# A change to a kernel

A Trainium2 kernel in raw Bass. Each change is traced through the code before it is run; then its result is given, and at the end why.

## The inputs

From the reference program:

~~~python
kernel_name = 'mk_early_fusion_embed_d1_tok_img2048_r4_3ef0eb'
~~~

The reference program's inputs, by name, type and shape:

~~~text
x: float32 [4, 128, 64, 2]
x_txt: int32 [4, 512]
L0_tok_log_dt: float32 [128, 2]
L0_tok_Lambda: float32 [64, 2]
L0_txt_emb_table: float32 [50257, 128]
L0_txt_conv_w: float32 [128, 128, 3]
L0_txt_conv_b: float32 [128]
L0_txt_spos0: float32 [128, 128]
L0_txt_spos1: float32 [128, 128]
L0_attn_q_weight: float32 [512, 512]
L0_attn_k_weight: float32 [512, 512]
L0_attn_v_weight: float32 [512, 512]
L0_attn_o_weight: float32 [512, 512]
L0_attn_q_bias: float32 [512]
L0_attn_k_bias: float32 [512]
L0_attn_v_bias: float32 [512]
L0_attn_o_bias: float32 [512]
L0_ffn_gate_w: float32 [8, 512]
L0_ffn_gate_b: float32 [8]
L0_ffn_w1: float32 [8, 1024, 512]
L0_ffn_b1: float32 [8, 1024]
L0_ffn_w2: float32 [8, 512, 512]
L0_ffn_b2: float32 [8, 512]
~~~

## The kernel

This version passes the check below. Parts that the changes do not touch are left out, as marked.

~~~python
from contextlib import ExitStack
import numpy as np
import concourse.bass as bass
from concourse import mybir
P = 128
F32 = mybir.dt.float32
BF16 = mybir.dt.bfloat16
I32 = mybir.dt.int32
U32 = mybir.dt.uint32
ALU = mybir.AluOpType
ACT = mybir.ActivationFunctionType
AX = mybir.AxisListType
B, H_SSM, N_SSM, L = 4, 128, 64, 512
D_EMB = 128
COMPS = 5
T = COMPS * P
TOK = B * T
TILES = TOK // P
HEADS, HD = 32, 16
CHUNK = 64
NCH = TOK // CHUNK
IT = L // P
EXP_N, TOPK = 8, 2
# ... lines 24 to 26 left out
STEPS_J, STEPS_I = 32, 16
# ... lines 28 to 31 left out
        self.eng, self.sem, self.n = eng, sem, 0
# ... lines 33 to 67 left out
def early_fusion_kernel(nc, a, out):
    ctx = ExitStack()
    with ctx:
# ... lines 71 to 87 left out
        ident = sb("ident", [P, P])
        identb = sb("identb", [P, P], BF16)
        ones = sb("ones", [P, P])
        hs = sb("hs", [P, TILES, L])
# ... lines 92 to 94 left out
        mv = sb("mv", [P, TILES, 2])
# ... lines 96 to 134 left out
        def load_o(sp):
            rows = a["o_wT"].rearrange("(i p) o -> p i o", p=P)
            for k in range(2):
                sp.dma_start(wTo[k], rows[:, k * IT // 2:(k + 1) * IT // 2]).then_inc(s_oin, 16)
# ... lines 139 to 160 left out
EARLY = B - 1
LATE_COLS = T * HEADS // P
def build_rows(nc, a, g):
    ident, identb, ones, hs, wTq, sw, swrow = (g[n] for n in ("ident", "identb", "ones", "hs", "wTq", "sw", "swrow"))
    mv = g["mv"]
    ctx = ExitStack()
    with ctx:
        def sb(name, shape, dt=F32):
            return ctx.enter_context(nc.sbuf_tensor(name, shape, dt))
        def sem(name):
            return nc.alloc_semaphore(name=name)
# ... lines 172 to 215 left out
        ps = [ctx.enter_context(nc.psum_tensor(f"p1_{i}", [P, 512], F32)) for i in range(8)]
# ... lines 217 to 221 left out
        s_smin, s_exp, s_share, s_sel = (sem(n) for n in ("softmax_maxima", "softmax_exps", "softmax_shares", "softmax_ready"))
# ... lines 223 to 232 left out
        BLOCKS = (slice(0, STEPS_J), slice(STEPS_J, STEPS_J + STEPS_I), slice(STEPS_J + STEPS_I, TRIG))
# ... lines 234 to 238 left out
        def _(sp):
# ... lines 240 to 242 left out
            for half in range(2):
                rows = slice(half * N_SSM, (half + 1) * N_SSM)
                sp.dma_start(lam[rows, :], a["L0_tok_Lambda"]).then_inc(s_ssmin, 16)
                sp.dma_start(Wc[rows], a["xT"].rearrange("r n c h -> n r c h")).then_inc(s_ssmin, 16)
# ... lines 247 to 262 left out
        def _(act):
# ... lines 264 to 291 left out
            def softmax_shares(k):
                act.wait_ge(s_share, k + 1)
                act.wait_ge(s_exp, NT * (k + 1))
                for t in range(NT):
                    act.activation(sel[:, t], sel[:, t], ACT.Copy, scale=share[:, k, t:t + 1]).then_inc(s_sel, 1)
# ... lines 297 to 299 left out
            act.activation(em[:, 0], z2[:, 0], ACT.Tanh, scale=0.5).then_inc(s_zf, 1)
# ... lines 301 to 329 left out
            for b in range(B):
                act.wait_ge(s_tp, 2 * B + b + 1)
                act.copy(hs[:, b * COMPS + 2], ps[4 + b][:]).then_inc(s_ev, 1)
            for b in range(B):
                act.wait_ge(s_tp, 3 * B + b + 1)
                act.activation(hs[:, b * COMPS + 3], ps[b][:], ACT.Identity, bias=convb[:]).then_inc(s_conv, 1)
# ... lines 336 to 342 left out
            for b in range(B):
                act.wait_ge(s_tp, 5 * B + b + 1)
                act.copy(hs[:, b * COMPS + 4], ps[b][:]).then_inc(s_ev, 1)
# ... lines 346 to 423 left out
        def _(dve):
# ... lines 425 to 443 left out
            def ssm_operands(q):
# ... lines 445 to 448 left out
                for part, dst in ((0, X1), (1, X2)):
                    cols = BLOCKS[1 + part]
# ... lines 451 to 457 left out
            dve.memset(ones[:], 1.0).then_inc(s_ones, 1)
# ... lines 459 to 471 left out
            turn = float(1 / (2 * np.pi))
# ... lines 473 to 487 left out
            dve.tensor_copy(identb[:], ident[:]).then_inc(s_ones, 1)
            for n in range(4):
# ... lines 490 to 492 left out
                dve.reciprocal(wrs[:, n], sw[:, n]).then_inc(s_wamax, 1)
# ... lines 494 to 540 left out
            dve.reciprocal(share[:, 0], total[:, 0]).then_inc(s_share, 1)
            ssm_angles(3)
            dve.wait_ge(s_wint, 4)
            for b in range(B):
                dve.wait_ge(s_ev, b + 1)
                dve.tensor_copy(hs[:, b * COMPS + 1], xT[:, b, 2:]).then_inc(s_rowx, 1)
# ... lines 547 to 564 left out
            dve.reciprocal(share[:, 1], total[:, 1]).then_inc(s_share, 1)
# ... lines 566 to 570 left out
            rows = hs[:].rearrange("p (c k) l -> p c k l", k=COMPS)[:, :, 0].rearrange("p c (i j) -> p c i j", i=STEPS_I)
# ... lines 572 to 579 left out
class Quantizer:
# ... lines 581 to 585 left out
        self.ident, self.ones, self.ps_t, self.ps_b = ident, ones, ps_t, ps_b
# ... lines 587 to 600 left out
    def tensor(self, pe, b):
        nb = self.NB
        pe.wait_ge(self.cmax_ready, b + 1)
        pe.transpose(self.ps_t[0:nb, 0:P], self.c1[:], self.ident[:]).then_inc(self.cmax_turned, 1)
        pe.wait_ge(self.tmax_ready, b + 1)
        pe.matmul(self.ps_b[:, 0:nb], self.ones[0:nb, :], self.diag[:], start=True, stop=True).then_inc(self.tmax_spread, 1)
    def gpsimd(self, pool, b, x):
# ... lines 608 to 610 left out
        pool.tensor_tensor(x3, x3, cb, ALU.subtract).then_inc(self.centred, 1)
    def vector(self, dve, chain, b, x, out, done):
# ... lines 613 to 633 left out
        dve.tensor_scalar(self.diag[:], self.ident[0:nb, 0:nb], self.tm[:], None, ALU.mult).then_inc(self.tmax_ready, 1)
# ... lines 635 to 653 left out
class GroupQuantizer:
    NB = T // CHUNK
    def __init__(self, nc, ctx, ident, ones, ps_t, ps_b, tag, batches, room=None):
        def sb(name, shape, dt=F32):
            return ctx.enter_context(nc.sbuf_tensor(f"{name}{tag}", shape, dt))
        def sem(name):
            return ctx.enter_context(nc.semaphore(f"{name}{tag}"))
        self.n = n = batches * self.NB
        self.ident, self.ones, self.ps_t, self.ps_b = ident, ones, ps_t, ps_b
# ... lines 663 to 673 left out
    def tensor(self, pe, k):
        n = self.n
        pe.wait_ge(self.cmax_ready, k + 1)
        pe.transpose(self.ps_t[0:n, 0:P], self.c1[:], self.ident[:]).then_inc(self.cmax_turned, 1)
        pe.wait_ge(self.tmax_ready, k + 1)
        pe.matmul(self.ps_b[:, 0:n], self.ones[0:n, :], self.diag[:], start=True, stop=True).then_inc(self.tmax_spread, 1)
    def columns(self, b):
        return slice(b * self.NB, (b + 1) * self.NB)
    def spread(self, ap):
        return ap.unsqueeze(3).broadcast_to([P, IT, self.NB, CHUNK])
# ... lines 684 to 693 left out
    def scales(self, dve, chain, k, ready):
# ... lines 695 to 706 left out
        dve.tensor_scalar(self.diag[:], self.ident[0:n, 0:n], self.tm[:], None, ALU.mult).then_inc(self.tmax_ready, 1)
# ... lines 708 to 739 left out
def project(nc, a, g):
    ident, ones, hs, wTq, sw, swrow = (g[n] for n in ("ident", "ones", "hs", "wTq", "sw", "swrow"))
    d_q, d_k, d_v, mv = g["d_q"], g["d_k"], g["d_v"], g["mv"]
    NB = Quantizer.NB
    ctx = ExitStack()
    with ctx:
        def sb(name, shape, dt=F32):
            return ctx.enter_context(nc.sbuf_tensor(name, shape, dt))
        def sem(name):
            return ctx.enter_context(nc.semaphore(name))
        xT = sb("xT2", [P, B, IT, T])
        qF = sb("qF2", [P, B, IT, T], BF16)
        xn = sb("xn", [P, 2, COMPS, L])
# ... lines 753 to 758 left out
        sd = sb("sd", [P, TILES])
# ... lines 760 to 766 left out
        ps = ctx.enter_context(nc.psum_tensor("p2", [P, 8, 512], F32))
# ... lines 768 to 771 left out
        s_var, s_std, s_xn, s_turn, s_xT = (sem(n) for n in ("variances", "deviations", "normed", "turned", "normed_turned"))
        s_q = sem("quantized")
        s_bmm, s_bt, s_btt, s_BT = (sem(n) for n in ("bias_products", "bias_rows", "bias_turned", "bias_columns"))
# ... lines 775 to 817 left out
        def _(act):
            act.wait_ge(s_var, 1)
            act.activation(sd[:], mv[:, :, 1], ACT.Sqrt).then_inc(s_std, 1)
            for r in range(TILES):
                b, c = divmod(r, COMPS)
                act.wait_ge(s_turn, r + 1)
# ... lines 824 to 834 left out
            for half in range(2):
                rows = slice(half * CHUNK, (half + 1) * CHUNK)
                act.copy(gtok[rows], g[rows, :, half]).then_inc(s_gtok, 1)
# ... lines 838 to 849 left out
        def _(pool):
# ... lines 851 to 855 left out
            def lo(k):
                pool.wait_ge(s_mid, k + 1)
                pool.tensor_tensor(parts[:, k % D, 2], r1[:, k % D], parts[:, k % D, 1], ALU.subtract).then_inc(s_lo[1], 1)
            for k in range(NQ):
# ... lines 860 to 862 left out
                pool.tensor_tensor(r1[:, k % D], y[:, k % D], parts[:, k % D, 0], ALU.subtract).then_inc(s_r1, 1)
# ... lines 864 to 867 left out
        def _(pe):
            for r in range(TILES):
                b, c = divmod(r, COMPS)
                pe.wait_ge(s_xn, r + 1)
# ... lines 872 to 875 left out
                mm.then_inc(s_turn, 1)
# ... lines 877 to 883 left out
            for n in range(2):
                pe.wait_ge(s_bt, n + 1)
# ... lines 886 to 888 left out
            for k, (w, o, b) in enumerate(QK):
                bank = 2 * (k % 2)
                if k < 2:
                    pe.wait_ge(s_q, B)
                    pe.wait_ge(s_bt, 3)
# ... lines 894 to 910 left out
        def _(dve):
# ... lines 912 to 918 left out
            dve.tensor_scalar(mv[:, :, 1], mv[:, :, 1], EPS_LN, None, ALU.add).then_inc(s_var, 1)
            dve.wait_ge(s_std, 1)
            chain(dve.reciprocal(sd[:], sd[:]))
            for r in range(TILES):
                b, c = divmod(r, COMPS)
                if b >= 2 and c == 0:
                    dve.wait_ge(s_turn, (b - 1) * COMPS)
                dve.tensor_scalar(xn[:, b % 2, c], hs[:, r], mv[:, r, 0:1], sd[:, r:r + 1],
                                  ALU.subtract, ALU.mult).then_inc(s_xn, 1)
# ... lines 928 to 940 left out
            for n in range(3):
                dve.wait_ge(s_bmm, n + 1)
                dve.tensor_tensor(Bt[:, n], bias[:, n], ps[0:NCH, n], ALU.subtract).then_inc(s_bt, 1)
# ... lines 944 to 950 left out
            def lo(k):
                dve.wait_ge(s_mid, k + 1)
                dve.tensor_tensor(parts[:, k % D, 2], r1[:, k % D], parts[:, k % D, 1], ALU.subtract).then_inc(s_lo[0], 1)
# ... lines 954 to 977 left out
def attend(nc, a, g):
    d_q, d_k, d_v, d_o, d_sum, ident, sums = (g[n] for n in ("d_q", "d_k", "d_v", "d_o", "d_sum", "ident", "sums"))
# ... lines 980 to 983 left out
    GH = 4
# ... lines 985 to 989 left out
    TURN = 4
# ... lines 991 to 1002 left out
    with ctx:
        def sb(name, shape, dt=F32):
            return ctx.enter_context(nc.sbuf_tensor(name, shape, dt))
        def sem(name):
            return ctx.enter_context(nc.semaphore(name))
# ... lines 1008 to 1019 left out
        ps = ctx.enter_context(nc.psum_tensor("p3", [P, 8, 512], F32))
# ... lines 1021 to 1047 left out
        def _(sp):
            def load(i, c):
                n, u = num(i, c), c % R
                rows = n * (GH * HD)
                for at, (q_part, k_part) in enumerate(PARTS):
                    part_rows = slice(at * HD, (at + 1) * HD)
                    for dst, src, part in ((qs, d_q, q_part), (ks, d_k, k_part)):
                        sp.dma_start(dst[u][part_rows].rearrange("p h t -> p (h t)"),
                                     src[part, bass.ds(rows, GH * HD)].rearrange("(c h) t -> c (h t)", h=GH)
# ... lines 1057 to 1075 left out
            for c in range(1, R + 1):
# ... lines 1077 to 1081 left out
                if c == 2:
                    sp.wait_ge(s_rs, 2)
                    sp.dma_start(d_sum[0:EARLY * HEADS], sums[0:EARLY * HEADS]).then_inc(s_rout, 16)
                    for u in range(2):
                        sp.wait_ge(s_wst[u], 16 * 3 * EXP_N // 2)
# ... lines 1087 to 1102 left out
        def _(pool):
# ... lines 1104 to 1111 left out
            for n in range(3 * EXP_N):
# ... lines 1113 to 1120 left out
                pool.tensor_tensor(lo, wf[u], hi, ALU.subtract).then_inc(s_wsp, 1)
                pool.wait_ge(s_wsp, 2 * n + 2)
                pool.dma_start(d_w[e, :, k * WPART:(k + 1) * WPART], wsplit[u]).then_inc(s_wst[u], 16)
                if n + 2 < 3 * EXP_N:
# ... lines 1125 to 1129 left out
        def _(pe):
            def first_pass(i, c, slot, static=False, turn=TURN):
# ... lines 1132 to 1135 left out
                if slot == turn:
                    if static and c == 0:
                        pe.transpose(out[0:GH * KT, 0:P], ident[:, 0:GH * KT], ident[:]).then_inc(s_m, 1)
                        return
                    pe.wait_ge(s_nmr, num(i, c))
                    pe.transpose(out[0:GH * KT, 0:P], nm[(c - 1) % 2][:], ident[:]).then_inc(s_m, 1)
# ... lines 1142 to 1145 left out
                q = slice(qt * P, (qt + 1) * P)
# ... lines 1147 to 1153 left out
            def second_pass(i, c, s, static=False):
# ... lines 1155 to 1161 left out
                k = slice(kt * P, (kt + 1) * P)
# ... lines 1163 to 1169 left out
            def add_values(i, c, kt):
# ... lines 1171 to 1175 left out
                for at, n in PIECES:
                    for h in range(GH):
                        rows = slice(32 * h, 32 * h + 32)
                        col = 512 * h + at if at < 512 else 512 * GH + REST * h
                        mm = pe.matmul(pv[rows, at:at + n], vs[u][:, kt, rows], src[:, col:col + n],
                                       start=kt == 0, stop=kt == KT - 1, tile_position=(0, 32 * h))
                mm.then_inc(s_pv, 1)
            def group(i, c, static=False, following=2):
                ahead = [(c + 1, slot) for slot in range(LEAD, M1)] if following >= 1 else []
                ahead += [(c + 2, slot) for slot in range(LEAD)] if following >= 2 else []
                for s in range(U2):
                    for cc, slot in ahead[s * M1 // U2:(s + 1) * M1 // U2]:
                        first_pass(i, cc, slot)
                    if following == 1 and s == M1 - LEAD + 3:
                        first_pass(i, c + 2, 0, turn=0)
# ... lines 1191 to 1212 left out
        def _(dve):
            def turned(i, c, slot=TURN):
                dve.wait_ge(s_m, M1 * num(i, c) + slot + 1)
                dve.tensor_copy(nmT[(c - 1) % 2][:], ps[0:GH * KT, first_bank(c, slot), 0:P]).then_inc(s_mfree, 1)
            def maxima(i, c):
                u, base = c % 2, M1 * num(i, c)
                for slot in range(M1):
                    if slot == TURN:
                        turned(i, c)
# ... lines 1222 to 1237 left out
            for c in range(R):
                maxima(NI - 2, c)
                if c >= 2:
                    part = sums[0:EARLY * HEADS, (c - 2) * T // 2:(c - 1) * T // 2]
                    dve.wait_ge(s_sumin, 16)
                    dve.reciprocal(part, part).then_inc(s_rs, 1)
            for c in range(R):
                maxima(NI - 1, c)
            turned(NI - 1, R, slot=0)
# ... lines 1247 to 1287 left out
UNIT = 256
RING = 3
WPART = 2 * IT * L
COLS = (TOK * TOPK - EXP_N) // P + EXP_N
SINGLES = EXP_N + 1
DOUBLES = (COLS - SINGLES) // 2
UNITS = DOUBLES + SINGLES
PER_RING = COLS // SINGLES
# ... lines 1296 to 1301 left out
def places():
    unit, col, spare = [], [], []
    pairs, ones = 0, 2 * DOUBLES
    for n in range(UNITS):
        at = pairs if tiles_in(n) == 2 else ones
# ... lines 1307 to 1309 left out
        pairs, ones = (at + 2, ones) if tiles_in(n) == 2 else (pairs, at + 1)
    return tuple(np.array(x, np.float32) for x in (unit, col, spare))
def route(nc, a, g):
    ident, ones, hs, wTq, swrow = (g[n] for n in ("ident", "ones", "hs", "wTq", "swrow"))
# ... lines 1314 to 1325 left out
    with ctx:
        def sb(name, shape, dt=F32):
            return ctx.enter_context(nc.sbuf_tensor(name, shape, dt))
        def sem(name):
            return ctx.enter_context(nc.semaphore(name))
# ... lines 1331 to 1333 left out
        gw = sb("gw", [P, IT, EXP_N])
        gbias = sb("gbias", [P, EXP_N])
        no8_row = sb("no8_row", [P, EXP_N])
        tri, lane_no = (sums[:, n * P:(n + 1) * P] for n in range(2))
        unit_no = sb("unit_no", [1, UNITS])
        col_no = sb("col_no", [P, COLS])
        tile_no = sb("tile_no", [P, TILES])
        my_lane = sb("my_lane", [P, 1])
        no_row = sb("no_row", [P, COLS])
        col_spare = sb("col_spare", [P, COLS])
        prob = sb("prob", [P, TOPK * TILES])
        pparts = sb("pparts", [P, 3, TOPK * TILES], BF16)
        ot = sb("ot", [P, COMPS, L])
        xn = sb("xn4", [P, 2, COMPS, L])
        x2T = sb("x2T", [P, 2, IT, P])
        bst = sb("bst4", [P, COMPS, 6])
        mv = sb("mv4", [P, TILES, 2])
        sd = sb("sd4", [P, TILES])
        lg, M1, M2, wk, wk2 = (sb(n, [P, TILES, EXP_N]) for n in ("lg", "M1", "M2", "wk", "wk2"))
        m1, m2, ix = (sb(n, [P, TILES]) for n in ("m1", "m2", "ix"))
        e8 = [sb(f"e8_{n}", [P, EXP_N]) for n in range(5)]
        share8, incl8 = (sb(n, [P, 2, EXP_N]) for n in ("share8", "incl8"))
        ends8 = sb("ends8", [P, 2, EXP_N])
        loose = sb("loose", [P, 1])
        idf, empty = (x[:].rearrange("p t e -> p (t e)")[:, 0:COLS] for x in (M1, M2))
        prest = wk[:].rearrange("p t e -> p (t e)")[:, 0:TOPK * TILES]
        slf, slc = sb("slf", [P, 2, TILES]), sb("slc", [P, 2, TILES])
        NS = 5
        cmp = sb("cmp", [1, UNITS, 2 * EXP_N])
        ue, ub = sb("ue", [1, UNITS]), sb("ub", [1, UNITS])
        PAIRS = TOPK * TILES
        bits = xT[:].rearrange("p b i t -> p (b i t)").bitcast(BF16)
        lane_is = bits[:, 0:PAIRS * P].rearrange("p (n l) -> p n l", n=PAIRS)
        col_is = bits[:, PAIRS * P:PAIRS * (P + NS * COLS)].rearrange("p (n s c) -> p n s c", n=PAIRS, s=NS)
        ps = ctx.enter_context(nc.psum_tensor("p4", [P, 8, 512], F32))
        quant.ps_t, quant.ps_b = ps[:, 6], ps[:, 6, P:]
        last = GroupQuantizer(nc, ctx, ident, ones, ps[:, 6], ps[:, 6, P:], "_last", 1)
# ... lines 1371 to 1373 left out
        s_rin = sem("router_inputs_in")
        c_dve = sem("p4_dve_chain")
        s_scales = [sem(f"context_scales_ready{k}") for k in range(2)]
        s_scaled, s_gtok = [sem(f"context_scaled{b}") for b in range(B)], sem("context_token_scales_ready")
        s_q, s_bmm, s_bt, s_omm, s_o, s_h2 = (sem(n) for n in (
            "ctx_quantized", "o_bias_products", "o_bias_rows", "o_products", "o_rows", "residual_added"))
        s_bout, s_badd = [sem(f"o_bias_out{k}") for k in range(2)], [sem(f"o_bias_added{b}") for b in range(B)]
        s_var, s_std, s_xn, s_turn, s_x2T, s_lg = (sem(n) for n in (
            "variances4", "deviations4", "normed4", "turned4", "normed_turned4", "logits"))
# ... lines 1383 to 1391 stand in the diff
                sp.wait_ge(s_bt, k + 1)
                rows = d_bias[0:EARLY] if k == 0 else d_bias[EARLY:B]
                sp.dma_start(rows.rearrange("b c h l -> (b c h) l"), Bt[k][:]).then_inc(s_bout[k], 16)
            def put_residual(b):
                sp.wait_ge(s_h2, COMPS * (b + 1))
                sp.dma_start(d_acc[b * T:(b + 1) * T].rearrange("(c p) l -> p c l", p=P),
                             hs[:, b * COMPS:(b + 1) * COMPS]).then_inc(s_acc, 16)
            def put_normed(b):
                sp.wait_ge(s_xn, COMPS * (b + 1))
                sp.dma_start(d_x2[b * T:(b + 1) * T].rearrange("(c p) l -> p c l", p=P), xn[:, b % 2]).then_inc(s_x2[b % 2], 16)
# ... lines 1402 to 1405 left out
            for dst, src in ((gw[:], a["gate_wT"].rearrange("(i p) e -> p i e", p=P)),
                             (gbias[:], a["L0_ffn_gate_b"].partition_broadcast(P)),
                             (no8_row[:], a["expert_no"].partition_broadcast(P)), (tri, a["tri"]),
                             (unit_no[:], a["unit_no"].unsqueeze(0)), (lane_no, a["lane_no"].partition_broadcast(P)),
# ... lines 1410 to 1412 left out
                             (my_lane[:], a["lane_no"].rearrange("(p o) -> p o", o=1))):
                sp.dma_start(dst, src).then_inc(s_rin, 16)
# ... lines 1415 to 1433 left out
        def _(pool):
            for b in range(B):
# ... lines 1436 to 1438 left out
                for half in range(2):
                    pool.dma_start(hs[half * CHUNK:(half + 1) * CHUNK, b * COMPS:(b + 1) * COMPS],
# ... lines 1441 to 1443 left out
            pool.wait_ge(s_tok, 1)
# ... lines 1445 to 1447 left out
        def _(act):
            def chunk(b, i, c):
                return xT[:, b, i, c * CHUNK:(c + 1) * CHUNK]
            def centre(b):
                q, k = group(b)
                act.wait_ge(q.bias_ready, k + 1)
                for i in range(IT):
                    for c in range(NB):
# ... lines 1456 to 1461 stand in the diff
                act.wait_ge(s_centred[b], 1)
                for i in range(IT):
                    for c in range(NB):
                        x = chunk(b, i, c)
                        ins = act.activation(x, x, ACT.Copy, scale=q.s[:, i, k * NB + c:k * NB + c + 1])
                        if turned is not None and (i * NB + c) % 8 == 7:
                            copy_turned(turned * COMPS + (i * NB + c) // 8)
                ins.then_inc(s_scaled[b], 1)
            def deviations(b):
                act.wait_ge(s_var, b + 1)
                tiles = slice(b * COMPS, (b + 1) * COMPS)
                act.activation(sd[:, tiles], mv[:, tiles, 1], ACT.Sqrt).then_inc(s_std, 1)
            def copy_turned(r):
                act.wait_ge(s_turn, r + 1)
                if r >= 2:
                    act.wait_ge(s_lg, r - 1)
                act.copy(x2T[:, r % 2].rearrange("p i t -> p (i t)"), ps[:, 4 + r % 2]).then_inc(s_x2T, 1)
            centre(1)
# ... lines 1480 to 1492 stand in the diff
        def _(pe):
            def row(r):
                b, c = divmod(r, COMPS)
                pe.wait_ge(s_q, b + 1)
                if r >= OB:
                    pe.wait_ge(s_o, r - OB + 1)
                for i in range(IT):
                    mm = pe.matmul(ps[:, r % OB], qF[:, b % 2, i, c * P:(c + 1) * P], wTq[3][:, i],
# ... lines 1501 to 1512 stand in the diff
                for i in range(IT):
# ... lines 1514 to 1522 stand in the diff
                    pe.wait_ge(s_bt, k)
# ... lines 1524 to 1558 stand in the diff
            def prepare(k, q, batches):
                q.scales(dve, chain, 0, s_scales[k])
                for half in range(2):
                    part = slice(half * CHUNK, (half + 1) * CHUNK)
                    dve.tensor_copy(gtok[part, batches[0] * COMPS:(batches[-1] + 1) * COMPS],
                                    q.gb[part].rearrange("p (t h) -> p t h", h=2)[:, :, half]).then_inc(s_gtok, 1)
                dve.wait_ge(s_bmm, k + 1)
                dve.tensor_tensor(Bt[k][:], bias[0:q.n], ps[0:q.n, 3], ALU.subtract).then_inc(s_bt, 1)
# ... lines 1567 to 1572 left out
            def residual(b):
                dve.wait_ge(s_gtok, 2 * (b // EARLY + 1))
                for r in range(b * COMPS, (b + 1) * COMPS):
                    dve.wait_ge(s_omm, r + 1)
                    dve.scalar_tensor_tensor(ot[:, r % COMPS], ps[:, r % OB], gtok[:, r:r + 1], swrow[:, 1],
# ... lines 1578 to 1581 left out
                    dve.tensor_tensor(hs[:, r], hs[:, r], ot[:, r % COMPS], ALU.add).then_inc(s_h2, 1)
            def variances(b):
                tiles = slice(b * COMPS, (b + 1) * COMPS)
                for c in range(COMPS):
                    dve.wait_ge(s_h2, b * COMPS + c + 1)
                    ins = dve.bn_stats(bst[:, c], hs[:, b * COMPS + c])
                chain(ins)
                for c in range(COMPS):
                    ins = dve.bn_aggr(mv[:, b * COMPS + c], bst[:, c])
                chain(ins)
                dve.tensor_scalar(mv[:, tiles, 1], mv[:, tiles, 1], EPS_LN, None, ALU.add).then_inc(s_var, 1)
            def normed(b):
                tiles = slice(b * COMPS, (b + 1) * COMPS)
                dve.wait_ge(s_std, b + 1)
# ... lines 1596 to 1602 stand in the diff
            prepare(0, quant, range(EARLY))
            dve.wait_ge(s_sumin, 16 + 16 * LATE_PARTS)
            dve.reciprocal(late[:], late[:]).then_inc(s_rs, 1)
            dve.wait_ge(s_centred[0], 1)
            quant.apply(dve, chain, 0, xT[:, 0], qF[:, 0], s_q)
            residual(0)
            variances(0)
# ... lines 1610 to 1620 left out
            residual(2)
            quantized(3)
            variances(2)
            normed(2)
            residual(3)
            variances(3)
            normed(3)
# ... lines 1628 to 1636 stand in the diff
                chain(dve.tensor_tensor(wk[:], wk[:], no8, ALU.mult))
                chain(dve.tensor_reduce(ix[:], wk[:], AX.X, ALU.min))
                chain(dve.tensor_tensor(sel_m[:], no8, spread(ix[:]), ALU.is_equal))
                if top is m1:
# ... lines 1641 to 1654 stand in the diff
            while step < TILES:
                chain(dve.tensor_copy(nxt[:, 0:step], cur[:, 0:step]))
                chain(dve.tensor_tensor(nxt[:, step:], cur[:, step:], cur[:, 0:TILES - step], ALU.add))
                cur, nxt, step = nxt, cur, 2 * step
            tiles8, first, limit, jump, odd_from = (e[:] for e in e8)
            pairs8, odd8 = share8[:, 0], share8[:, 1]
            chain(dve.tensor_scalar(tiles8, cur[:, TILES - 1], 1.0 / P, 0.5 - 0.5 / P, ALU.mult, ALU.add))
            chain(dve.tensor_scalar(tiles8, tiles8, MAGIC, MAGIC, ALU.add, ALU.subtract))
            chain(dve.tensor_scalar(pairs8, tiles8, 0.5, -0.25, ALU.mult, ALU.add))
            chain(dve.tensor_scalar(pairs8, pairs8, MAGIC, MAGIC, ALU.add, ALU.subtract))
            chain(dve.scalar_tensor_tensor(odd8, pairs8, -2.0, tiles8, ALU.mult, ALU.add))
            chain(dve.tensor_copy(incl8[:], share8[:]))
            for e in range(1, EXP_N):
                chain(dve.tensor_tensor(incl8[:, :, e:e + 1], incl8[:, :, e - 1:e], share8[:, :, e:e + 1], ALU.add))
            chain(dve.tensor_scalar(ends8[:, 0], incl8[:, 0], 2.0, None, ALU.mult))
            chain(dve.tensor_scalar(loose[:], ends8[:, 0, EXP_N - 1:EXP_N], float(2 * DOUBLES), None, ALU.max))
            chain(dve.tensor_scalar(ends8[:, 1], incl8[:, 1], loose[:], None, ALU.add))
            chain(dve.tensor_tensor(cmp[:], unit_no[:].unsqueeze(2).broadcast_to([1, UNITS, 2 * EXP_N]),
                                    ends8[0:1].rearrange("p a e -> p (a e)").unsqueeze(1).broadcast_to(
                                        [1, UNITS, 2 * EXP_N]), ALU.is_ge))
            chain(dve.tensor_reduce(ue[:], cmp[:], AX.X, ALU.add))
            chain(dve.tensor_scalar(ub[:], ue[:], float(EXP_N), -float(EXP_N), ALU.is_ge, ALU.mult))
            chain(dve.tensor_tensor(ue[:], ue[:], ub[:], ALU.add))
            dve.tensor_scalar(unit_e[:], ue[:], float(EXP_N - 1), None, ALU.min).then_inc(s_unit, 1)
            chain(dve.tensor_scalar(limit, incl8[:, 0], float(UNIT), None, ALU.mult))
            chain(dve.scalar_tensor_tensor(first, pairs8, -float(UNIT), limit, ALU.mult, ALU.add))
            chain(dve.tensor_tensor(odd_from, ends8[:, 1], odd8, ALU.subtract))
            chain(dve.scalar_tensor_tensor(jump, odd_from, float(P), limit, ALU.mult, ALU.subtract))
            chain(dve.tensor_tensor(nxt[:, 1:], cur[:, 0:TILES - 1], first.unsqueeze(1).broadcast_to([P, TILES - 1, EXP_N]), ALU.add))
            chain(dve.tensor_copy(nxt[:, 0], first))
            chain(dve.tensor_tensor(nxt[:], nxt[:], ps[:, 0, 0:TILES * EXP_N].rearrange("p (t e) -> p t e", e=EXP_N), ALU.add))
            chain(dve.tensor_tensor(cur[:], nxt[:], limit.unsqueeze(1).broadcast_to([P, TILES, EXP_N]), ALU.is_ge))
            chain(dve.tensor_tensor(cur[:], cur[:], jump.unsqueeze(1).broadcast_to([P, TILES, EXP_N]), ALU.mult))
            chain(dve.tensor_tensor(nxt[:], nxt[:], cur[:], ALU.add))
            for k, sel_m in enumerate((M1, M2)):
                chain(dve.tensor_tensor(cur[:], sel_m[:], nxt[:], ALU.mult))
                chain(dve.tensor_reduce(slf[:, k], cur[:], AX.X, ALU.add))
            chain(dve.tensor_scalar(slc[:], slf[:], 1.0 / P, -0.5 + 0.5 / P, ALU.mult, ALU.add))
            chain(dve.tensor_scalar(slc[:], slc[:], MAGIC, MAGIC, ALU.add, ALU.subtract))
            chain(dve.scalar_tensor_tensor(slf[:], slc[:], -float(P), slf[:], ALU.mult, ALU.add))
            pairs_col = slc[:].rearrange("p k t -> p (k t)").unsqueeze(2)
            one_hot = col_is[:, :, NS - 1]
            chain(dve.tensor_tensor(one_hot, col_no[:].unsqueeze(1).broadcast_to([P, PAIRS, COLS]),
                                    pairs_col.broadcast_to([P, PAIRS, COLS]), ALU.is_equal))
            for k in range(TOPK):
                tiles = slice(k * TILES, (k + 1) * TILES)
# ... lines 1701 to 1721 stand in the diff
            dve.wait_ge(s_token, 2)
            shares = ps[:, 3, 0:3 * COLS].rearrange("p (s c) -> p s c", s=3)
            chain(dve.tensor_copy(slot_prob[:], shares[:, 0]))
            chain(dve.tensor_tensor(slot_prob[:], slot_prob[:], shares[:, 1], ALU.add))
            chain(dve.tensor_tensor(slot_prob[:], slot_prob[:], shares[:, 2], ALU.add))
def experts(nc, a, g):
    identb, unit_e, slot_row, slot_prob, wTq = (g[n] for n in ("identb", "unit_e", "slot_row", "slot_prob", "wTq"))
# ... lines 1729 to 1731 left out
    Q = UNIT // P
    NU = UNITS
    ctx = ExitStack()
    with ctx:
        def sb(name, shape, dt=F32):
            return ctx.enter_context(nc.sbuf_tensor(name, shape, dt))
        def sem(name):
            return ctx.enter_context(nc.semaphore(name))
# ... lines 1740 to 1753 left out
        ps = ctx.enter_context(nc.psum_tensor("p5", [P, 8, 512], F32))
        turned = [ps[:, q].bitcast(BF16).rearrange("p (s t r) -> p t s r", s=2, t=IT) for q in range(Q)]
# ... lines 1756 to 1763 left out
        s_g1, s_sg, s_u, s_yf, s_yh, s_yl = (sem(n) for n in (
            "first_products", "gates", "gated", "activated", "activated_hi", "activated_lo"))
# ... lines 1766 to 1771 left out
        def _(sp):
# ... lines 1773 to 1779 left out
            def load_biases(n):
                c = n % RING
                e = sp.value_load(unit_e[0:1, n:n + 1], min_val=0, max_val=EXP_N - 1)
# ... lines 1783 to 1791 left out
            for j in range(first_tile(NU - 1), COLS):
                sp.wait_ge(*added(j))
            for h in range(0, 4, 2):
                rows = slice(h * TOK // 4, (h + 1) * TOK // 4)
                sp.dma_start(rows_out[rows], d_acc[rows]).then_inc(s_out, 16)
# ... lines 1797 to 1815 left out
        def _(pe):
            def num(i, c):
                return RING * i + c
            def turn(i, c):
                pe.wait_ge(s_xl, num(i, c) + 1)
                for q in range(tiles_in(c)):
                    for s in range(2):
                        for t in range(IT):
                            mm = pe.transpose(turned[q][:, t, s], xs[c % RING][:, q, s, t * P:(t + 1) * P], identb[:])
                    mm.then_inc(s_tx, 1)
            def unit(i, c, first=False, last=False):
                n, rows, tiles = num(i, c), rows_in(c), range(tiles_in(c))
# ... lines 1828 to 1831 left out
                for o in range(IT):
                    if not first:
                        pe.wait_ge(s_yf, IT * (n - 1) + o + 1)
                    for k in range(2):
                        out = ps[:, 2 + o, k * UNIT:k * UNIT + rows]
                        cols = slice(o * P, (o + 1) * P)
                        for t in range(IT):
                            for m, (ws, xs) in enumerate(PRODUCTS):
                                mm = pe.matmul(out, w[c][:, k, ws, t, cols], x[c][:, t, xs, 0:rows], start=t == 0 and m == 0,
                                               stop=t == IT - 1 and m == 2)
                    mm.then_inc(s_g1, 1)
                if not last:
                    turn(i, c + 1)
                pe.wait_ge(s_w[c][1], 16 * (i + 1))
                def second(q, inner):
                    for t in inner:
                        if q == 0:
                            pe.wait_ge(s_yl, IT * n + t + 1)
                        for m, (ws, ys) in enumerate(PRODUCTS):
# ... lines 1851 to 1860 left out
            turn(0, 0)
# ... lines 1862 to 1869 left out
        def _(act):
            def copy_rows(n):
                act.wait_ge(s_tx, first_tile(n) + 1)
                act.copy(x[n % RING][:, :, :, 0:P], turned[0]).then_inc(s_xa, 1)
# ... lines 1874 to 1882 left out
            for n in range(NU):
                c, rows = n % RING, rows_in(n)
                act.wait_ge(s_bs, 2 * (n + 1))
                for o in range(IT):
                    act.wait_ge(s_g1, IT * n + o + 1)
                    act.activation(sg[o % 2][:, 0:rows], ps[:, 2 + o, 0:rows], ACT.Sigmoid, scale=1.702,
# ... lines 1889 to 1892 left out
                    act.copy(y[c][:, o, 0, 0:rows], yf[o % 2][:, 0:rows]).then_inc(s_yh, 1)
# ... lines 1894 to 1898 left out
                for q in range(tiles_in(n)):
# ... lines 1900 to 1902 left out
                    act.activation(b2p[q][:], b2[c][:], ACT.Copy, scale=slot_prob[:, j:j + 1]).then_inc(s_b2p, 1)
            for j in range(first_tile(NU - 1), COLS):
                act.wait_ge(*added(j))
            for h in range(1, 4, 2):
                rows = slice(h * TOK // 4, (h + 1) * TOK // 4)
                act.dma_start(rows_out[rows], d_acc[rows]).then_inc(s_out, 16)
        @block.vector
        def _(dve):
            def copy_rows(n):
# ... lines 1912 to 1914 left out
                dve.tensor_copy(x[n % RING][:, :, :, P:2 * P], turned[1]).then_inc(s_xd, 1)
            def split_lo(n):
                c = n % RING
                dve.wait_ge(s_xh, n + 1)
                dve.tensor_tensor(xs[c][:, 0:tiles_in(n), 1], xg[c][:, 0:tiles_in(n)], xs[c][:, 0:tiles_in(n), 0],
                                  ALU.subtract).then_inc(s_xl, 1)
# ... lines 1921 to 1923 left out
            for n in range(NU):
                c, rows = n % RING, rows_in(n)
# ... lines 1926 to 1929 left out
                for o in range(IT):
                    gate, lin = (ps[:, 2 + o, k * UNIT:k * UNIT + rows] for k in range(2))
                    gated, made = sg[o % 2][:, 0:rows], yf[o % 2][:, 0:rows]
                    dve.wait_ge(s_sg, IT * n + o + 1)
                    dve.scalar_tensor_tensor(gated, gate, b1[c][:, 0, o:o + 1], gated, ALU.add, ALU.mult).then_inc(s_u, 1)
# ... lines 1935 to 1937 left out
                    dve.tensor_tensor(y[c][:, o, 1, 0:rows], made, y[c][:, o, 0, 0:rows], ALU.subtract).then_inc(s_yl, 1)
# ... lines 1939 to 1961 left out
def lay_out(inputs):
    use = ["L0_tok_Lambda", "L0_txt_emb_table", "L0_txt_conv_b", "L0_txt_spos0", "L0_txt_spos1"]
# ... lines 1964 to 1977 left out
    w1 = np.asarray(inputs["L0_ffn_w1"]).reshape(EXP_N, L, 2, L)
    put["w1T"] = np.ascontiguousarray(w1.transpose(0, 2, 3, 1))
    put["w2T"] = np.ascontiguousarray(np.asarray(inputs["L0_ffn_w2"]).transpose(0, 2, 1))
    b1 = np.asarray(inputs["L0_ffn_b1"]).reshape(EXP_N, IT, P, 2)
    put["b1P"] = np.ascontiguousarray(b1.transpose(0, 2, 3, 1)).reshape(EXP_N, P, 2 * IT)
    return put | shape_constants()
~~~

## The check

Each version is built for the chip and then run in the instruction-level simulator with its race detector on. The run must end, and the outputs must be finite and agree with the reference within bounds. A version can fail by a data race, a semaphore race, a deadlock, NaN or inf, wrong values, a read of memory that it has not written, or a refusal by the build. The simulator fills memory that was never written with NaN and refuses most reads of bytes that still belong to an earlier tile.

## Change 1, to the kernel above

~~~diff
--- before.py
+++ after.py
@@ -1383,9 +1383,10 @@
         s_x2 = [sem(f"normed_out{n}") for n in range(2)]
         s_m, s_rank, s_d, s_e, s_place, s_token = (sem(n) for n in (
             "choices", "ranks", "logit_gap", "gap_exp", "places_ready", "tokens_of_slots"))
-        s_tok = sem("slot_tokens_ready")
+        s_tok, s_share, s_gsum = sem("slot_tokens_ready"), sem("shares_placed"), sem("gate_sums")
         block = ctx.enter_context(nc.Block())
         OB = 3
+        GATES_FIRST = 3
         @block.sync
         def _(sp):
             def put_bias(k):
@@ -1456,6 +1457,9 @@
                         x = chunk(b, i, c)
                         ins = act.activation(x, x, ACT.Identity, bias=q.ncb[:, i, k * NB + c:k * NB + c + 1])
                 ins.then_inc(s_centred[b], 1)
+            def turned_rows(b, rows):
+                for c in rows:
+                    copy_turned(b * COMPS + c)
             def scale(b, turned=None):
                 q, k = group(b)
                 act.wait_ge(s_gtok, 2 * (b // EARLY + 1))
@@ -1480,13 +1484,13 @@
             scale(1)
             centre(2)
             deviations(0)
-            scale(2)
+            scale(2, turned=0)
             centre(3)
-            scale(3, turned=0)
+            scale(3)
             for b in range(1, B):
+                turned_rows(b, range(GATES_FIRST))
                 deviations(b)
-                for r in range(b * COMPS, (b + 1) * COMPS):
-                    copy_turned(r)
+                turned_rows(b, range(GATES_FIRST, COMPS))
             act.wait_ge(s_d, 1)
             act.activation(m2[:], m2[:], ACT.Exp).then_inc(s_e, 1)
         @block.tensor
@@ -1501,12 +1505,11 @@
                                    start=i == 0, stop=i == IT - 1)
                 mm.then_inc(s_omm, 1)
             def turn(r):
-                pe.wait_ge(s_xn, r + 1)
+                pe.wait_ge(s_h2, r + 1)
                 if r >= 2:
                     pe.wait_ge(s_x2T, r - 1)
                 for i in range(IT):
-                    mm = pe.transpose(ps[:, 4 + r % 2, i * P:(i + 1) * P],
-                                      xn[:, r // COMPS % 2, r % COMPS, i * P:(i + 1) * P], ident[:])
+                    mm = pe.transpose(ps[:, 4 + r % 2, i * P:(i + 1) * P], hs[:, r, i * P:(i + 1) * P], ident[:])
                 mm.then_inc(s_turn, 1)
             def logits(r):
                 pe.wait_ge(s_x2T, r + 1)
@@ -1514,9 +1517,14 @@
                     mm = pe.matmul(ps[:, 7, r * EXP_N:(r + 1) * EXP_N], x2T[:, r % 2, i], gw[:, i],
                                    start=i == 0, stop=i == IT - 1)
                 mm.then_inc(s_lg, 1)
-            def rows(b):
-                for c in range(COMPS):
+            def rows(b, which):
+                for c in which:
                     row(b * COMPS + c)
+            def gate_sums():
+                pe.wait_ge(s_bt, 2)
+                for i in range(IT):
+                    mm = pe.matmul(ps[:, 3, 0:EXP_N], ones[:], gw[:, i], start=i == 0, stop=i == IT - 1)
+                mm.then_inc(s_gsum, 1)
             def bias_rows(k, q):
                 pe.wait_ge(s_oin, 48)
                 if k:
@@ -1524,35 +1532,46 @@
                 for i in range(IT):
                     mm = pe.matmul(ps[0:q.n, 3], q.ncb[:, i], wTo[2 * i // IT][:, i % (IT // 2)], start=i == 0, stop=i == IT - 1)
                 mm.then_inc(s_bmm, 1)
-            def gates(b):
-                pe.wait_ge(s_rin, 160)
-                for r in range(b * COMPS, (b + 1) * COMPS):
-                    turn(r)
-                    if r > b * COMPS:
-                        logits(r - 1)
-                logits((b + 1) * COMPS - 1)
+            def gate(r):
+                turn(r)
+                if r:
+                    logits(r - 1)
+            def gates(b, which):
+                for c in which:
+                    gate(b * COMPS + c)
             quant.tensor(pe, 0)
             bias_rows(0, quant)
-            rows(0)
+            rows(0, range(COMPS))
+            pe.wait_ge(s_rin, 160)
+            gates(0, range(COMPS))
             last.tensor(pe, 0)
             bias_rows(1, last)
-            rows(1)
-            gates(0)
-            rows(2)
-            gates(1)
-            rows(3)
-            gates(2)
-            gates(3)
+            rows(1, range(COMPS))
+            gate_sums()
+            for b in range(1, B - 1):
+                gates(b, range(GATES_FIRST))
+                rows(b + 1, range(OB))
+                for c in range(GATES_FIRST, COMPS):
+                    gates(b, [c])
+                    rows(b + 1, [c])
+            gates(B - 1, range(COMPS))
+            logits(TILES - 1)
             pe.wait_ge(s_m, 1)
             pe.matmul(ps[:, 0, 0:TILES * EXP_N], tri, wk2[:].rearrange("p t e -> p (t e)"), start=True, stop=True)
             pe.matmul(ps[:, 1, 0:TILES * EXP_N], ones[:], wk2[:].rearrange("p t e -> p (t e)"), start=True, stop=True
                       ).then_inc(s_rank, 1)
-            for k, cols in enumerate((slice(0, 2), slice(2, NS))):
-                pe.wait_ge(s_place, k + 1)
+            for n in range(PAIRS):
+                if n % TILES == 0:
+                    pe.wait_ge(s_place, n // TILES + 1)
+                mm = pe.matmul(ps[:, 2, 0:2 * COLS], lane_is[:, n], col_is[:, n, 0:2].rearrange("p s c -> p (s c)"),
+                               start=n == 0, stop=n == PAIRS - 1)
+            mm.then_inc(s_token, 1)
+            for k in range(NS - 2):
+                pe.wait_ge(s_share, k + 1)
                 for n in range(PAIRS):
-                    mm = pe.matmul(ps[:, 2 + k, 0:(cols.stop - cols.start) * COLS], lane_is[:, n],
-                                   col_is[:, n, cols].rearrange("p s c -> p (s c)"), start=n == 0, stop=n == PAIRS - 1)
-                mm.then_inc(s_token, 1)
+                    mm = pe.matmul(ps[:, 3, k * COLS:(k + 1) * COLS], lane_is[:, n], col_is[:, n, 2 + k],
+                                   start=n == 0, stop=n == PAIRS - 1)
+            mm.then_inc(s_token, 1)
         @block.vector
         def _(dve):
             chain = Chain(dve, c_dve)
@@ -1596,7 +1615,6 @@
                 chain(dve.reciprocal(sd[:, tiles], sd[:, tiles]))
                 if b >= 2:
                     dve.wait_ge(s_x2[b % 2], 16 * (b // 2))
-                    dve.wait_ge(s_turn, COMPS * (b - 1))
                 for r in range(b * COMPS, (b + 1) * COMPS):
                     dve.tensor_scalar(xn[:, b % 2, r % COMPS], hs[:, r], mv[:, r, 0:1], sd[:, r:r + 1],
                                       ALU.subtract, ALU.mult).then_inc(s_xn, 1)
@@ -1628,9 +1646,13 @@
             no8 = no8_row[:].unsqueeze(1).broadcast_to([P, TILES, EXP_N])
             def spread(ap):
                 return ap.unsqueeze(2).broadcast_to([P, TILES, EXP_N])
+            dve.wait_ge(s_gsum, 1)
+            chain(dve.tensor_tensor(wk[:], spread(mv[:, :, 0]), ps[:, 3, 0:EXP_N].unsqueeze(1).broadcast_to([P, TILES, EXP_N]), ALU.mult))
             dve.wait_ge(s_lg, TILES)
-            chain(dve.tensor_tensor(lg[:], ps[:, 7, 0:TILES * EXP_N].rearrange("p (t e) -> p t e", e=EXP_N),
-                                    gbias[:].unsqueeze(1).broadcast_to([P, TILES, EXP_N]), ALU.add))
+            chain(dve.tensor_tensor(lg[:], ps[:, 7, 0:TILES * EXP_N].rearrange("p (t e) -> p t e", e=EXP_N), wk[:],
+                                    ALU.subtract))
+            chain(dve.tensor_tensor(lg[:], lg[:], spread(sd[:]), ALU.mult))
+            chain(dve.tensor_tensor(lg[:], lg[:], gbias[:].unsqueeze(1).broadcast_to([P, TILES, EXP_N]), ALU.add))
             for top, sel_m in ((m1, M1), (m2, M2)):
                 chain(dve.tensor_reduce(top[:], lg[:], AX.X, ALU.max))
                 chain(dve.tensor_tensor(wk[:], lg[:], spread(top[:]), ALU.is_equal))
@@ -1641,14 +1663,6 @@
                     chain(dve.scalar_tensor_tensor(lg[:], sel_m[:], -3e38, lg[:], ALU.mult, ALU.add))
             dve.tensor_tensor(wk2[:], M1[:], M2[:], ALU.add).then_inc(s_m, 1)
             dve.tensor_tensor(m2[:], m2[:], m1[:], ALU.subtract).then_inc(s_d, 1)
-            dve.wait_ge(s_e, 1)
-            chain(dve.tensor_scalar(m1[:], m2[:], 1.0, None, ALU.add))
-            chain(dve.reciprocal(prob[:, 0:TILES], m1[:]))
-            chain(dve.tensor_tensor(prob[:, TILES:], m2[:], prob[:, 0:TILES], ALU.mult))
-            chain(dve.tensor_copy(pparts[:, 0], prob[:]))
-            chain(dve.tensor_tensor(prest, prob[:], pparts[:, 0], ALU.subtract))
-            chain(dve.tensor_copy(pparts[:, 1], prest))
-            chain(dve.tensor_tensor(pparts[:, 2], prest, pparts[:, 1], ALU.subtract))
             dve.wait_ge(s_rank, 1)
             chain(dve.tensor_copy(wk[:], ps[:, 1, 0:TILES * EXP_N].rearrange("p (t e) -> p t e", e=EXP_N)))
             cur, nxt, step = wk, lg, 1
@@ -1701,21 +1715,28 @@
                 chain(dve.tensor_tensor(col_is[:, tiles, 0], one_hot[:, tiles],
                                         tile_no[:].unsqueeze(2).broadcast_to([P, TILES, COLS]), ALU.mult))
             chain(dve.tensor_scalar(col_is[:, :, 1], one_hot, my_lane[:], None, ALU.mult))
-            dve.tensor_tensor(lane_is, lane_no.unsqueeze(1).broadcast_to([P, PAIRS, P]),
-                              slf[:].rearrange("p k t -> p (k t)").unsqueeze(2).broadcast_to([P, PAIRS, P]),
-                              ALU.is_equal).then_inc(s_place, 1)
+            for k in range(TOPK):
+                dve.tensor_tensor(lane_is[:, k * TILES:(k + 1) * TILES], lane_no.unsqueeze(1).broadcast_to([P, TILES, P]),
+                                  slf[:, k].unsqueeze(2).broadcast_to([P, TILES, P]), ALU.is_equal).then_inc(s_place, 1)
+            dve.wait_ge(s_e, 1)
+            chain(dve.tensor_scalar(m1[:], m2[:], 1.0, None, ALU.add))
+            chain(dve.reciprocal(prob[:, 0:TILES], m1[:]))
+            chain(dve.tensor_tensor(prob[:, TILES:], m2[:], prob[:, 0:TILES], ALU.mult))
+            chain(dve.tensor_copy(pparts[:, 0], prob[:]))
+            chain(dve.tensor_tensor(prest, prob[:], pparts[:, 0], ALU.subtract))
+            chain(dve.tensor_copy(pparts[:, 1], prest))
+            chain(dve.tensor_tensor(pparts[:, 2], prest, pparts[:, 1], ALU.subtract))
             def weighted(n):
                 return dve.tensor_tensor(col_is[:, :, 2 + n], one_hot,
                                          pparts[:, n].unsqueeze(2).broadcast_to([P, PAIRS, COLS]), ALU.mult)
-            chain(weighted(0))
-            chain(weighted(1))
             chain(dve.tensor_scalar(no_row[:], col_spare[:], my_lane[:], None, ALU.add))
             dve.wait_ge(s_token, 1)
             found = ps[:, 2, 0:2 * COLS].rearrange("p (s c) -> p s c", s=2)
             chain(dve.tensor_scalar(idf, found[:, 1], -float(P), None, ALU.add))
             chain(dve.scalar_tensor_tensor(idf, found[:, 0], float(P), idf, ALU.mult, ALU.add))
             dve.tensor_scalar(slot_token[:], idf, 0.0, None, ALU.max).then_inc(s_tok, 1)
-            weighted(2).then_inc(s_place, 1)
+            for k in range(NS - 2):
+                weighted(k).then_inc(s_share, 1)
             chain(dve.tensor_scalar(empty, found[:, 0], 0.0, None, ALU.is_equal))
             chain(dve.tensor_tensor(empty, empty, no_row[:], ALU.mult))
             chain(dve.tensor_tensor(slot_row[:], empty, idf, ALU.add))
~~~

### Trace

1. Hunks in order.
 - Semaphores: adds `s_share` ("shares_placed"), `s_gsum` ("gate_sums") and `GATES_FIRST = 3`.
 - ACT: adds `turned_rows`; `turned=0` moves from `scale(3)` to `scale(2)`; `deviations(b)` falls between copies 0..2 and 3..4.
 - PE `turn`: reads `hs[:, r]` after `s_h2`, formerly `xn` after `s_xn`.
 - PE: `gate_sums` in bank 3, a new interleaving of rows and gates, token sums split into bank 2 and three groups in bank 3.
 - DVE: `normed` loses its `s_turn` wait. The logits gain the mean and deviation correction.
 - DVE: the softmax moves after `lane_is`, `lane_is` becomes two writes, and all three `weighted` calls follow `s_token` 1.

2. Sizes: T=640, TOK=2560, TILES=20, EARLY=3, NB=10, PAIRS=40. COLS = 5112//128 + 8 = 47. Bank 2 takes 94 columns, bank 3 takes 141 or 8, and bank 7 takes 160. All fit in 512 fp32.

3. Can PE stall in `gates(0)`, now ahead of `last.tensor`? Turn 0 needs `s_h2` 1. It comes from `residual(0)`, which DVE reaches after `prepare(0, ...)` and `quant.apply`, fed by `quant.tensor`, `bias_rows(0)` and `rows(0)`. ACT must reach `scale(2, turned=0)`. `centre(2)` and `scale(2)` belong to the first group (`s_gtok` 2), and `deviations(0)` needs only `variances(0)`. None of these needs `last`.

4. The copies inside `scale(2)`: 4·10 = 40 chunks, so copies fall after chunks 7, 15, 23, 31, 39, for r=0..4. Copy 2 waits `s_turn` 3 and `s_lg` 1. PE issues turn 0, turn 1, logits 0, turn 2 (`s_x2T` 1), logits 1, and so on. Copy 4 needs turn 4, which needs `s_x2T` 3, supplied by copy 2. The last wait in `gates(0)` is logits 3 with `s_x2T` 4. PE then reaches `last.tensor`, so `scale(3)` can proceed. That cycle is absent.

5. The wait `s_rin` 160 now stands before `bias_rows(1, last)`. Would SP hold the ten loads behind `put_bias(1)`, which needs `s_bt` 2? The calls before the load loop are among lines 1402 to 1405, left out, so that order cannot be decided and is carried as a residual risk.

6. Middle trip, b=1.
 - PE does gates 5, 6, 7. Turn 5 needs `s_x2T` 4; logits 4 needs 5, from copy 4. Copy 7 needs `s_lg` 6, from logits 5 in gate 6. Logits 6 needs copy 6.
 - Rows 10..12 need `s_q` 3, and `s_o` 8, 9, 10, these three from `residual(1)`.
 - Gate 8 needs copy 7 for logits 7. ACT then performs `deviations(1)`, which a DVE `normed(1)` would await, without needing rows of batch 2.
 - Row 13 needs `s_o` 11, the first tile of `residual(2)`, whose product row 10 is already issued. Gate 9 needs copy 8, after `deviations(1)`.

7. Trip b=2, where DVE's order is printed: `residual(2)`, `quantized(3)`, `variances(2)`, `normed(2)`, `residual(3)`. Gates 10..12 need `s_h2` 13. Rows 15..17 need `s_q` 4 and `s_o` 13..15. `normed(2)` needs `deviations(2)`, which follows copies 10..12, and those need only gates 10..12. Row 18 needs `s_o` 16, from `residual(3)`, which needs row 15. The cycle does not close.

8. Last trip: gates 15..19 need `s_h2` up to 20. ACT makes copies 15..17, then `deviations(3)` after `variances(3)`, then copies 18 and 19. `logits(TILES - 1)` waits `s_x2T` 20, and `s_lg` ends at 20.

9. Does dropping `dve.wait_ge(s_turn, COMPS * (b - 1))` free `xn` too early? PE no longer reads `xn`. Its remaining printed outside reader is `put_normed`, covered by `dve.wait_ge(s_x2[b % 2], 16 * (b // 2))`. `hs[:, r]` is read by PE after the add that increments `s_h2`; later uses printed are reads.

10. Bank 3: `gate_sums` follows `pe.wait_ge(s_bt, 2)`, so both bias reads are over. DVE reads the sums after `s_gsum` 1, while PE may be in banks 4, 5 and 7. PE rewrites bank 3 only after `s_share` 1, much later in DVE order. `gw` is loaded by the earlier `s_rin` wait. Its three share groups each run to their stop before the next start; as the Trainium skill's PSUM page states, `first_mm` clears bits and not data, so finished columns survive. Bank 7's logits groups are likewise sequential.

11. Formula: raw h·gw minus mean·sum(gw), times the reciprocal deviation, plus bias. It equals the normalised logits in exact arithmetic. `mv[:, :, 0]` and `sd[:]` are [P,20], spread to [P,20,8]; all four `normed` calls have chained the reciprocals. Each DVE instruction has one PSUM input (`lg` takes bank 7 and SBUF `wk`). Rounding stays at fp32 scale.

12. Moved softmax: does something overwrite its operands meanwhile? `prest` aliases `wk`, which may be `cur` or `nxt`, last read when `slf` is formed, already chained. `m2` is safe until `s_e`; `m1` is read by the subtraction that raises `s_d`, which precedes `s_e`. `idf` and `empty` alias M1 and M2, both read earlier.

13. Token sums: n=0 waits `s_place` 1 and n=20 waits 2, matching the two `lane_is` halves. The `col_is` planes 0 and 1 were chained before. `s_token` 1 comes after n=39, and 2 after the last share group.

14. `one_hot` is plane 4. `weighted(0)` and `weighted(1)` read it, and `weighted(2)` overwrites it in place, now with no chain between. Is that a race? It is a write after a read on one engine: weighted(1) was issued first. The Trainium skill's VectorE page describes that engine's queue as strict FIFO, and its stale cases are reads after writes; neither states that a write after a read needs no wait, so this pair stays a doubt. No result of one `weighted` is read by the next. PE reads plane 2+k only after `s_share` k+1, so plane 4 is complete first, and planes 2 and 3 are not rewritten.

15. Weighing: no fault found. The riskiest accesses are the in-place plane 4 write and the earlier `s_rin` wait. PE's new read of `hs` closes on `pe.wait_ge(s_h2, r + 1)`. The SP order is unprinted and cannot carry a verdict. The forecast is a pass.

Verdict before the run: it passes the check (chance of passing: 77 in 100).

### Result

The version passed the check. It also gave the right result on a Trainium2 chip.

## Why change 1 passed

A near version failed with a data race:

~~~text
PsumBankConflict: PSUM bank conflict (core 0): DVE READ(p4) and the earlier PE WRITE(p4) both use PSUM bank 7, partitions 0-31, and nothing orders them: the earlier instruction is PE instruction #4899 and engine DVE is only synchronized with PE instructions through #4879.
Prior Instruction I-7600 :  PE Matmult out=[dt.float32@p4_set+3728:[[4096, 128], [1, 8]]] in=[dt.float32@gw_set+24:[[32, 128], [1, 8]], dt.float32@x2T_set+384:[[1024, 128], [1, 128]]] start_tensor_calc=False stop_tensor_calc=True tile_size=(128, 128) tile_position=(0, 0)  update:S[logits]++1
[cut]
~~~

From that version to this one:

~~~diff
--- before.py
+++ after.py
@@ -1384,5 +1384,5 @@
         s_m, s_rank, s_d, s_e, s_place, s_token = (sem(n) for n in (
             "choices", "ranks", "logit_gap", "gap_exp", "places_ready", "tokens_of_slots"))
-        s_tok, s_share = sem("slot_tokens_ready"), sem("shares_placed")
+        s_tok, s_share, s_gsum = sem("slot_tokens_ready"), sem("shares_placed"), sem("gate_sums")
         block = ctx.enter_context(nc.Block())
         OB = 3
@@ -1522,7 +1522,8 @@
                     row(b * COMPS + c)
             def gate_sums():
-                pe.wait_ge(s_rin, 160)
+                pe.wait_ge(s_bt, 2)
                 for i in range(IT):
-                    pe.matmul(ps[:, 7, TILES * EXP_N:(TILES + 1) * EXP_N], ones[:], gw[:, i], start=i == 0, stop=i == IT - 1)
+                    mm = pe.matmul(ps[:, 3, 0:EXP_N], ones[:], gw[:, i], start=i == 0, stop=i == IT - 1)
+                mm.then_inc(s_gsum, 1)
             def bias_rows(k, q):
                 pe.wait_ge(s_oin, 48)
@@ -1542,9 +1543,10 @@
             bias_rows(0, quant)
             rows(0, range(COMPS))
-            gate_sums()
+            pe.wait_ge(s_rin, 160)
             gates(0, range(COMPS))
             last.tensor(pe, 0)
             bias_rows(1, last)
             rows(1, range(COMPS))
+            gate_sums()
             for b in range(1, B - 1):
                 gates(b, range(GATES_FIRST))
@@ -1645,7 +1647,6 @@
             def spread(ap):
                 return ap.unsqueeze(2).broadcast_to([P, TILES, EXP_N])
-            dve.wait_ge(s_lg, 1)
-            chain(dve.tensor_tensor(wk[:], spread(mv[:, :, 0]), ps[:, 7, TILES * EXP_N:(TILES + 1) * EXP_N].unsqueeze(1)
-                                    .broadcast_to([P, TILES, EXP_N]), ALU.mult))
+            dve.wait_ge(s_gsum, 1)
+            chain(dve.tensor_tensor(wk[:], spread(mv[:, :, 0]), ps[:, 3, 0:EXP_N].unsqueeze(1).broadcast_to([P, TILES, EXP_N]), ALU.mult))
             dve.wait_ge(s_lg, TILES)
             chain(dve.tensor_tensor(lg[:], ps[:, 7, 0:TILES * EXP_N].rearrange("p (t e) -> p t e", e=EXP_N), wk[:],
~~~

The riskiest new read is DVE's read of the gate column sums. PE is still writing logits to bank 7 near that point, so this version puts sums read before the last logits group in another bank. This version writes `ps[:, 3, 0:EXP_N]` with `mm.then_inc(s_gsum, 1)`, and DVE reads after `dve.wait_ge(s_gsum, 1)`. Bank 3 is free: `pe.wait_ge(s_bt, 2)` puts both bias reads before the sums, and PE next writes it after `s_share` 1, behind DVE's read.

The near version kept the sums in bank 7 at `TILES * EXP_N` (column 160) and read them after `dve.wait_ge(s_lg, 1)`. That orders the sums and the first logits group, not the later ones. The message's write is at offset 3728 = 7·512 + 144, so tile 18; `gw_set+24` is i = 3, its last matmul. DVE was synchronized only through #4879, and this is #4899. The columns (144..151 against 160..167) are disjoint; the blamed read is likely the `wk` multiply.

The rule, in the message and the Trainium skill's PSUM page alike, is conflict by bank and 32-partition quadrant, not by address. The page says a chip raises an error there; the near version on a chip: not run.

The trace in hindsight. The forecast was right. Step 10 decided it: it places the sums in bank 3, between the `s_bt` 2 wait and the `s_share` 1 rewrite, away from PE's "banks 4, 5 and 7". It covers the near version's hazard, though step 15 ranked other accesses as riskier.

Step 14 is false in one citation: "The Trainium skill's VectorE page describes that engine's queue as strict FIFO". The PSUM and TensorE pages say that; the VectorE page supplies only the stale read-after-write cases. The run reported no race on plane 4.

Recounted and right: COLS 47, 40 chunks with five copies, and the `s_x2T`, `s_lg` and `s_o` values of steps 4 and 6 to 8.

Step 5 left the SP order open because of left-out lines; the pass settles that the early `s_rin` wait does not deadlock.

To carry over. When a small PSUM result is parked in unused columns of a bank that another accumulation still writes, check that the reader waits for every PE write to that bank and quadrant that is not itself held behind the read, not only for the one producing its columns.
